# A change to a kernel

A Trainium2 kernel in raw Bass. Each change is traced through the code before it is run; then its result is given, and at the end why.

## The inputs

From the reference program:

~~~python
kernel_name = 'mk_gnn_preln_d4_gnn_r64_3d1b52'
~~~

The reference program's inputs, by name, type and shape:

~~~text
x: float32 [100000, 64]
src: int32 [50000]
dst: int32 [50000]
edge_attr_64: float32 [50000, 64]
L0_gnn_W3: float32 [128, 64]
L0_gnn_b3: float32 [128]
L0_gnn_W4: float32 [64, 128]
L0_gnn_b4: float32 [64]
L1_gnn_W: float32 [64, 64]
L1_gnn_b: float32 [64]
L1_gnn_eps: float32 []
L2_gnn_attn_w: float32 [1, 128]
L2_gnn_temp: float32 [9]
~~~

## The kernel

This version passes the check below. Parts that the changes do not touch are left out, as marked.

~~~python
_N, _E, _D = 100000, 50000, 64
def _build(nc, x, src, dst, edge_attr, W3, b3, W4, b4, W1, b1, eps, attn_w, temp, out):
    import math
    from contextlib import ExitStack
    import concourse.bass as bass
    from concourse import mybir
    f32, f16, i32 = mybir.dt.float32, mybir.dt.float16, mybir.dt.int32
    ALU = mybir.AluOpType
    ACT = mybir.ActivationFunctionType
    AXX = mybir.AxisListType.X
    ds = bass.ds
    P = 128
    N, E, D = _N, _E, _D
    HID = W3.shape[0]
    CH = 14
    NCH = 28
    COLS = CH * NCH
    EP = P * COLS
    assert EP >= E and NCH % 2 == 0
    LASTP = E - (P - 1) * COLS
    assert 0 < LASTP <= COLS
    FC = COLS
    XC = COLS + 2
    AW = D + 3
    REG = EP + 1
    ZERO = EP
    TILE = P * CH
    NT = -(-N // TILE)
    assert NT % 2 == 0
    LOB = 1024
    NHI = -(-N // LOB)
    PAD = 1 << 20
    BIG = 1 << 22
    NEG = -1e38
    LN_EPS = 1e-5
    LEAK = 0.01
# ... lines 37 to 40 left out
    ctx = ExitStack()
    with ctx:
        def sb(name, shape, dt=f32):
            return ctx.enter_context(nc.sbuf_tensor(name, shape, dt))
        def sem(name):
            return ctx.enter_context(nc.semaphore(name))
        def dram(name, shape, dt=f32):
            return nc.dram_tensor(name, shape, dt, kind="Internal").ap()
        tab_a = dram("tab_a", [N + EP, D])
        tab_b = dram("tab_b", [N + EP, D])
        tab_c = dram("tab_c", [N + EP, D])
        tab_d = dram("tab_d", [N + REG, AW])
        tab_e = dram("tab_e", [N + REG, D])
# ... lines 54 to 58 left out
        X = sb("X", [P, XC, D])
# ... lines 60 to 76 left out
        after = sb("after", [P, COLS])
        dinv = sb("dinv", [P, XC])
# ... lines 79 to 91 left out
        F_DST, F_SEAT, F_TAB, F_SEAT_W, F_TAB_W, F_OUT = range(6)
# ... lines 93 to 99 left out
        w3T = sb("w3T", [P, HID])
        w4T = sb("w4T", [HID, D])
        w1T = sb("w1T", [P, D])
        b3c = sb("b3c", [HID, 1])
        b4b = sb("b4b", [P, D])
        b1b = sb("b1b", [P, D])
        eps1 = sb("eps1", [P, 1])
        attn = sb("attn", [P, 2 * D])
        tempb = sb("tempb", [P, K2 + 1])
        mixb = sb("mixb", [P, K3 + 1])
# ... lines 110 to 112 left out
        G = sb("G", [P, 2, CH, AW])
# ... lines 114 to 116 left out
        xin = sb("xin", [P, 2, CH, D])
        own = xin
        SL = 2 * CH * D
# ... lines 120 to 123 left out
        U = shared[0:HID, 0:SL].rearrange("p (h q n) -> p h q n", h=2, q=CH // 2)
        ea = shared[:, SL:2 * SL].rearrange("p (s j f) -> p s j f", s=2, j=CH)
        DT = shared[:, 2 * SL:2 * SL + 2 * P].rearrange("p (a b) -> p a b", a=2)
        ET = shared[:, 2 * SL + 2 * P:2 * SL + 4 * P].rearrange("p (a b) -> p a b", a=2)
        carry = sb("carry", [P, AW])
        agg = sb("agg", [P, CH, D])
# ... lines 130 to 132 left out
        rowsA = sb("rowsA", [P, CH, D])
        rowsB = sb("rowsB", [P, CH, D])
        rowsC = sb("rowsC", [P, CH, D])
        rowsD = sb("rowsD", [P, CH, AW])
        rowsE = sb("rowsE", [P, CH, D])
        hT = sb("hT", [P, CH // 2, P])
# ... lines 139 to 143 left out
        FR = sb("FR", [P, 2, AW])
        fown = sb("fown", [P, 2, D])
        TF = sb("TF", [P, P + 1])
        IT = sb("IT", [P, P])
        MF = sb("MF", [P, P + 1])
# ... lines 149 to 152 left out
        iota16 = half[:, 0:LOB]
        hot_lo = half[:, LOB:3 * LOB].rearrange("p (a b) -> p a b", a=2)
        hot_hi = half[:, 3 * LOB:3 * LOB + 2 * P].rearrange("p (a b) -> p a b", a=2)
        iotaN = lookI[:, :, 3].bitcast(i32)
        placeI = idxC
        TR = ctx.enter_context(nc.psum_tensor("TR", [P, 1024], f32))
        HP = ctx.enter_context(nc.psum_tensor("HP", [P, 4, 512], f32))
        MI = ctx.enter_context(nc.psum_tensor("MI", [P, 512], f32))
        HI = HP[:, 0:2, :]
        iotas = sem("iotas")
        cleared = sem("cleared")
# ... lines 164 to 167 left out
        dve_step = sem("dve_step")
# ... lines 169 to 189 left out
        x_loaded = [sem("x_loaded0"), sem("x_loaded1")]
        out_stored = [sem("out_stored0"), sem("out_stored1")]
        rows_ready = sem("rows_ready")
        stored = {k: sem(f"stored_{k}") for k in "abcde"}
        var_ready = sem("var_ready")
        sd_ready = sem("sd_ready")
        dif_ready = sem("dif_ready")
        exp_ready = sem("exp_ready")
        mixed_ready = sem("mixed_ready")
        rowsT_ready = sem("rowsT_ready")
        rowsT_copied = sem("rowsT_copied")
        hid_ready = sem("hid_ready")
        hid_copied = sem("hid_copied")
        conv_ready = sem("conv_ready")
        to_turn = sem("to_turn")
        turned = sem("turned")
        f_gathered = sem("f_gathered")
        f_ready = sem("f_ready")
        f_stored = sem("f_stored")
        step_done = sem("step_done")
        final_ready = [sem("final_ready0"), sem("final_ready1")]
# ... lines 211 to 213 left out
        class Reached:
            def __init__(self, eng, name):
                self.eng, self.reg = eng, eng.alloc_register(name)
                eng.reg_mov(self.reg, 0)
            def more(self, n):
                self.eng.reg_add(self.reg, self.reg, n)
                return self.reg
            def skip(self, n):
                self.eng.reg_add(self.reg, self.reg, n)
        sp_waited, pool_waited, pe_waited = sem("sp_waited"), sem("pool_waited"), sem("pe_waited")
        def cols(t, c, n=CH):
            return t[:, ds(c * n, n)]
        def seats(table, first, c):
            return table[first:first + EP, :].rearrange("(p j) f -> p j f", p=P)[:, ds(c * CH, CH), :]
        def nodes(table, first):
            return table[ds(first, TILE), :].rearrange("(p j) f -> p j f", p=P)
        def wide(t, n=D):
            return t.unsqueeze(2).to_broadcast([t.shape[0], t.shape[1], n])
        def flat_rows(t, R):
            return t.unsqueeze(1).to_broadcast([P, R, t.shape[1]])
        TILES = [t * TILE for t in range(NT - 1)] + [N - TILE]
        block = ctx.enter_context(nc.Block())
        @block.sync
        def _(sp):
            r_used = [Reached(sp, f"sp_used{s}") for s in (0, 1)]
# ... lines 239 to 246 left out
            for t, v in ((b4b, b4), (b1b, b1), (tempb, temp)):
                sp.dma_start(t[:, :], v.unsqueeze(0).to_broadcast([P, t.shape[1]])).then_inc(loaded, 16)
            sp.dma_start(eps1[:, :], eps.unsqueeze(0).to_broadcast([P, 1])).then_inc(loaded, 16)
            sp.dma_start(attn[:, :], attn_w.to_broadcast([P, 2 * D])).then_inc(loaded, 16)
            sp.wait_ge(cleared, 1)
            B = P - 1
# ... lines 253 to 274 left out
            with sp.Fori(0, NT // 2 - 1) as i:
                for s in (0, 1):
                    sp.wait_ge(out_stored[s], r_out[s].reg)
                    sp.sem_inc(sp_waited, 1)
                    r_out[s].skip(16)
                    sp.dma_start(xin[:, s, :, :], nodes(x, (2 * i + s) * TILE)).then_inc(x_loaded[s], 16)
            for s in (0, 1):
                sp.wait_ge(out_stored[s], r_out[s].reg)
                sp.sem_inc(sp_waited, 1)
                r_out[s].skip(16)
                sp.dma_start(xin[:, s, :, :], nodes(x, TILES[NT - 2 + s])).then_inc(x_loaded[s], 16)
            for s in (0, 1):
                sp.wait_ge(out_stored[s], r_out[s].reg)
                sp.sem_inc(sp_waited, 1)
            r_fs = Reached(sp, "sp_fs")
            r_st = {k: Reached(sp, f"sp_stored_{k}") for k in "abc"}
            for k, t in (("a", tab_a), ("b", tab_b), ("c", tab_c)):
                if k == "c":
                    sp.wait_ge(ea_padded, 32)
                sp.wait_ge(stored[k], r_st[k].more(16 * (NCH + NT)))
                sp.sem_inc(sp_waited, 1)
                sp.wait_ge(f_stored, r_fs.more(16))
                sp.sem_inc(sp_waited, 1)
                with sp.Fori(0, NCH // 2) as i:
                    for s in (0, 1):
                        c = 2 * i + s
                        sp.wait_ge(used[s], r_used[s].reg)
                        sp.sem_inc(sp_waited, 1)
                        r_used[s].skip(1)
# ... lines 304 to 314 left out
        def _(pool):
# ... lines 316 to 328 left out
            def last_row(table):
                pool.reg_add(bound, zero, table.shape[0] - 1)
            def gather(to, table, index, s):
                pool.indirect_dma_start(to, None, table, bass.IndirectOffsetOnAxis(ap=index, axis=0),
                                        bounds_check=bound, oob_is_err=False).then_inc(s, 16)
            def scatter(table, index, frm, s):
                pool.indirect_dma_start(table, bass.IndirectOffsetOnAxis(ap=index, axis=0), frm, None,
                                        bounds_check=bound, oob_is_err=False).then_inc(s, 16)
# ... lines 337 to 407 left out
            def sweep(table, idx, W, done=gathered):
                with pool.Fori(0, NCH // 2) as i:
                    for s in (0, 1):
                        pool.wait_ge(used[s], r_used[s].reg)
                        pool.sem_inc(pool_waited, 1)
                        r_used[s].skip(1)
                        pool.wait_ge(raw_stored[s], r_raw[s].reg)
                        pool.sem_inc(pool_waited, 1)
                        r_raw[s].skip(16)
                        pool.tensor_copy(idxs[:, s, :], cols(idx, 2 * i + s)).then_inc(pool_step, 1)
                        pool.wait_ge(pool_step, r_step.more(1))
                        pool.sem_inc(pool_waited, 1)
                        last_row(table)
                        for j in range(CH):
                            gather(G[:, s, j, 0:W], table, idxs[:, s, j:j + 1], done[s])
            def front_sums(table, col, W):
                for s in (0, 1):
                    pool.wait_ge(raw_stored[s], r_raw[s].reg)
                    pool.sem_inc(pool_waited, 1)
                last_row(table)
                gather(FR[:, 0, 0:W], table, fidx[:, col:col + 1], f_gathered)
            def front_rows(table, col, frm):
                pool.wait_ge(f_ready, r_fr.more(1))
                pool.sem_inc(pool_waited, 1)
                last_row(table)
                scatter(table, fidx[:, col:col + 1], frm, f_stored)
                pool.wait_ge(f_stored, r_fs.more(16))
                pool.sem_inc(pool_waited, 1)
            r_fs.skip(0)
            r_stored = {k: Reached(pool, f"pool_stored_{k}") for k in "abcde"}
            front_rows(tab_a, F_TAB_W, rowsA[:, 0, :])
            pool.wait_ge(stored["a"], r_stored["a"].more(16 * (NCH + NT)))
            pool.sem_inc(pool_waited, 1)
            sweep(tab_a, idxA, D)
            front_sums(raw, F_SEAT, D)
            front_rows(tab_b, F_TAB_W, rowsB[:, 0, :])
            pool.wait_ge(stored["b"], r_stored["b"].more(16 * (NCH + NT)))
            pool.sem_inc(pool_waited, 1)
            sweep(tab_b, idxA, D)
            front_sums(raw, F_SEAT, D)
            front_rows(tab_c, F_TAB_W, rowsC[:, 0, :])
            pool.wait_ge(stored["c"], r_stored["c"].more(16 * (NCH + NT)))
            pool.sem_inc(pool_waited, 1)
            sweep(tab_c, idxA, D)
            front_sums(raw, F_SEAT, D)
            front_rows(tab_d, F_TAB_W, rowsD[:, 0, :])
            pool.wait_ge(stored["d"], r_stored["d"].more(16 * (NCH + NT)))
            pool.sem_inc(pool_waited, 1)
            pool.wait_ge(zeros_stored, 64)
            pool.wait_ge(step_done, r_sd.more(1))
# ... lines 458 to 465 left out
                front_sums(tab_d, F_TAB, AW)
                front_rows(tab_d, F_TAB_W, FR[:, 0, :])
            front_rows(tab_e, F_TAB_W, rowsE[:, 0, :])
            pool.wait_ge(stored["e"], r_stored["e"].more(16 * (NCH + NT)))
            pool.sem_inc(pool_waited, 1)
            pool.wait_ge(step_done, r_sd.more(1))
            pool.sem_inc(pool_waited, 1)
# ... lines 473 to 481 left out
            for s in (0, 1):
                pool.wait_ge(out_stored[s], 16 * NT // 2)
            r_fin = [Reached(pool, f"pool_fin{s}") for s in (0, 1)]
            last_row(out)
            with pool.Fori(0, NCH // 2) as i:
                for s in (0, 1):
                    pool.wait_ge(final_ready[s], r_fin[s].more(1))
                    pool.sem_inc(pool_waited, 1)
                    pool.wait_ge(scattered[s], r_sc[s].reg)
                    pool.sem_inc(pool_waited, 1)
                    r_sc[s].skip(16 * CH)
# ... lines 493 to 499 left out
            for s in (0, 1):
                pool.wait_ge(scattered[s], r_sc[s].reg)
                pool.sem_inc(pool_waited, 1)
            pool.wait_ge(final_stored, 16)
            pool.wait_ge(look_stored, 16)
        @block.scalar
        def _(act):
# ... lines 507 to 512 left out
            def root(R):
                act.wait_ge(var_ready, r_var.more(1))
                nc.scalar.activation(lnw[:, 4, 0:R], lnw[:, 3, 0:R], ACT.Sqrt, bias=lneps[:, 0:1],
                                     scale=1.0 / D).then_inc(sd_ready, 1)
            def turn_copy(R):
                act.wait_ge(rowsT_ready, r_rt.more(1))
                q = R // 2
                for a, b in ((0, min(q, 4)), (4, q)):
                    if b > a:
                        last = nc.scalar.activation(hT[:, a:b, :].rearrange("p a b -> p (a b)"),
                                                    TR[:, a * P:b * P], ACT.Copy)
                last.then_inc(rowsT_copied, 1)
            def hidden(R):
                turn_copy(R)
                act.wait_ge(hid_ready, r_hid.more(1))
                q = R // 2
                for h in (0, 1):
                    for g, (a, b) in enumerate(((0, min(q, 4)), (4, q))):
                        if b > a:
                            last = nc.scalar.activation(U[:, h, a:b, :].rearrange("p a b -> p (a b)"),
                                                        HP[:, 2 * h + g, 0:(b - a) * P], ACT.Relu,
                                                        bias=b3c[:, 0:1])
                last.then_inc(hid_copied, 1)
            def store_rows(to, frm, s):
                act.wait_ge(rows_ready, r_rows.more(1))
                act.dma_start(to, frm).then_inc(s, 16)
            def store_raw(to, s, W):
                act.wait_ge(raw_ready, r_raw.more(1))
                act.dma_start(to, G[:, s, :, 0:W]).then_inc(raw_stored[s], 16)
            def exps():
                act.wait_ge(dif_ready, r_dif.more(1))
                nc.scalar.activation(expd[:, :], dif[:, :], ACT.Exp).then_inc(exp_ready, 1)
# ... lines 545 to 552 left out
                root(CH)
                store_rows(seats(tab_a, N, c), rowsA[:, :, :], stored["a"])
            root(2)
            def dense(s, first):
                root(CH)
                store_rows(nodes(tab_a, first), rowsA[:, :, :], stored["a"])
                hidden(CH)
                store_rows(nodes(tab_b, first), rowsB[:, :, :], stored["b"])
                root(CH)
                store_rows(nodes(tab_c, first), rowsC[:, :, :], stored["c"])
                turn_copy(CH)
                root(CH)
                store_rows(nodes(tab_d, first), rowsD[:, :, :], stored["d"])
                root(CH)
                store_rows(nodes(tab_e, first), rowsE[:, :, :], stored["e"])
                store_rows(nodes(out, first), xin[:, s, :, :], out_stored[s])
            with act.Fori(0, NT // 2 - 1) as i:
                for s in (0, 1):
                    dense(s, (2 * i + s) * TILE)
            dense(0, TILES[NT - 2])
            act.wait_ge(out_stored[0], 16 * NT // 2)
            dense(1, TILES[NT - 1])
            with act.Fori(0, NCH // 2) as i:
                for s in (0, 1):
                    store_raw(seats(raw, 0, 2 * i + s), s, D)
# ... lines 578 to 614 left out
        def _(pe):
# ... lines 616 to 619 left out
            r_turn = Reached(pe, "pe_turn")
            r_hot = Reached(pe, "pe_hot")
            r_hu = Reached(pe, "pe_hu")
            def turn(rows, R):
                for q in range(R // 2):
                    last = nc.tensor.transpose(TR[:, q * P:(q + 1) * P],
                                               rows[:, 2 * q:2 * q + 2, :].rearrange("p a b -> p (a b)"),
                                               ident[:, :])
                last.then_inc(rowsT_ready, 1)
                pe.wait_ge(rowsT_copied, r_rt.more(1))
                pe.sem_inc(pe_waited, 1)
            def hidden(rows, R):
                turn(rows, R)
                q = R // 2
                for h in (0, 1):
                    for g, (a, b) in enumerate(((0, min(q, 4)), (4, q))):
                        if b > a:
                            last = nc.tensor.matmul(HP[:, 2 * h + g, 0:(b - a) * P],
                                                    w3T[h * D:(h + 1) * D, :],
                                                    hT[h * D:(h + 1) * D, a:b, :].rearrange("p a b -> p (a b)"),
                                                    start=True, stop=True)
                last.then_inc(hid_ready, 1)
                pe.wait_ge(hid_copied, r_hid.more(1))
                pe.sem_inc(pe_waited, 1)
                for r in range(R):
                    last = nc.tensor.matmul(TR[:, r * D:(r + 1) * D], U[:, r % 2, r // 2, :], w4T[:, :],
                                            start=True, stop=True)
                last.then_inc(conv_ready, 1)
            def linear(rows, R):
                turn(rows, R)
                for r in range(R):
                    h = r % 2
                    at = h * 512 + r // 2 * D
                    last = nc.tensor.matmul(TR[:, at:at + D], hT[h * D:(h + 1) * D, r // 2, :],
                                            w1T[h * D:(h + 1) * D, :], start=True, stop=True)
                last.then_inc(conv_ready, 1)
            def turn_one(to, frm, n):
                pe.wait_ge(to_turn, r_turn.more(1))
                pe.sem_inc(pe_waited, 1)
                nc.tensor.transpose(to, frm, ident[0:n, 0:n]).then_inc(turned, 1)
            pe.wait_ge(iotas, 1)
            pe.wait_ge(loaded, 16 * 20)
# ... lines 662 to 670 left out
            with pe.Fori(0, NCH):
                pe.wait_ge(hist_used, r_hu.reg)
                pe.sem_inc(pe_waited, 1)
                r_hu.skip(1)
                for j in range(CH):
                    pe.wait_ge(hot_ready, r_hot.more(1))
                    pe.sem_inc(pe_waited, 1)
                    for h in (0, 1):
                        last = nc.tensor.matmul(HI[0:NHI, h, :], hot_hi[:, j % 2, 0:NHI],
                                                hot_lo[:, j % 2, h * 512:(h + 1) * 512],
                                                start=(j == 0), stop=(j == CH - 1))
                    last.then_inc(hot_used, 1)
            pe.wait_ge(wcopied, 1)
            r_rows.skip(NCH)
            with pe.Fori(0, NT):
                pe.wait_ge(rows_ready, r_rows.more(1))
                pe.sem_inc(pe_waited, 1)
                hidden(rowsA, CH)
                r_rows.skip(5)
                pe.wait_ge(mixed_ready, r_mix.more(1))
                pe.sem_inc(pe_waited, 1)
                linear(agg, CH)
            def carry_turns(W):
                turn_one(MI[0:W, 0:P], carry[:, 0:W], P)
                turn_one(MI[:, 128:128 + W], IT[0:W, :], W)
            with pe.Fori(0, NCH):
                pe.wait_ge(mixed_ready, r_mix.more(1))
                pe.sem_inc(pe_waited, 1)
                hidden(agg, CH)
            carry_turns(D)
            pe.wait_ge(mixed_ready, r_mix.more(1))
            pe.sem_inc(pe_waited, 1)
            hidden(agg, 2)
            carry_turns(D)
            with pe.Fori(0, NCH):
                pe.wait_ge(mixed_ready, r_mix.more(1))
                pe.sem_inc(pe_waited, 1)
                linear(agg, CH)
            carry_turns(D)
            pe.wait_ge(mixed_ready, r_mix.more(1))
            pe.sem_inc(pe_waited, 1)
            linear(agg, 2)
            def spread_turns():
                turn_one(MI[0:1, 0:P], fm[:, 0:1], P)
                turn_one(MI[:, 128:129], row[:, 1, 0:P], 1)
# ... lines 716 to 725 left out
        def _(dve):
# ... lines 727 to 741 left out
            def nth():
                steps[0] += 1
                return steps[0]
            def fresh():
                dve.sem_clear(dve_step)
                steps[0] = 0
# ... lines 748 to 794 left out
            def at_front(to, arr):
                v.tensor_tensor(tmpA[:, :], front[:, :], arr, ALU.mult).then_inc(dve_step, 1)
                dve.wait_ge(dve_step, nth())
                v.tensor_reduce(to, tmpA[:, :], AXX, ALU.add).then_inc(dve_step, 1)
                dve.wait_ge(dve_step, nth())
# ... lines 800 to 826 left out
            dve.wait_ge(weightsT, 1)
            v.tensor_copy(w3T[:, :], TR[:, 0:P])
            v.tensor_copy(w4T[:, :], TR[:, P:P + D])
            v.tensor_copy(w1T[:, :], TR[:, 2 * P:2 * P + D]).then_inc(dve_step, 1)
            dve.wait_ge(dve_step, nth())
            dve.sem_inc(wcopied, 1)
            def to_pe():
                dve.sem_inc(to_turn, 1)
                dve.wait_ge(turned, r_turned.more(1))
# ... lines 836 to 841 left out
            to_pe()
            v.tensor_copy(allcT[:, :], MI[:, 0:P]).then_inc(dve_step, 1)
            dve.wait_ge(dve_step, nth())
            to_pe()
            v.tensor_copy(noendT[:, :], MI[0:1, 0:P]).then_inc(dve_step, 1)
            dve.wait_ge(dve_step, nth())
            v.memset(row[:, :, :], 0.0)
# ... lines 849 to 854 left out
            to_pe()
            v.tensor_tensor_scan(row[:, 0, 1:P + 1], allcT[0:1, :], MI[0:1, 0:P], 0.0, ALU.mult, ALU.add).then_inc(dve_step, 1)
            dve.wait_ge(dve_step, nth())
            v.tensor_tensor(row[:, 1, 0:P], row[:, 0, 0:P], c0T[0:1, :], ALU.mult).then_inc(dve_step, 1)
            dve.wait_ge(dve_step, nth())
            to_pe()
            v.tensor_copy(fm[:, 1:2], MI[:, 128:129]).then_inc(dve_step, 1)
            dve.wait_ge(dve_step, nth())
            v.scalar_tensor_tensor(tmpA[:, :], front[:, :], fm[:, 1:2], tmpA[:, :], ALU.mult, ALU.add).then_inc(dve_step, 1)
# ... lines 864 to 915 left out
            def norm(xr, to, R):
                m_sum, m_dif, m2, var, sd, rs = (lnw[:, k, 0:R] for k in range(6))
                for r in range(R):
                    last = v.bn_stats(st[:, r, :], xr[:, r, :])
                last.then_inc(dve_step, 1)
                dve.wait_ge(dve_step, nth())
                v.tensor_tensor(m_sum, st[:, 0:R, 1], st[:, 0:R, 4], ALU.add)
                v.tensor_tensor(m2, st[:, 0:R, 2], st[:, 0:R, 5], ALU.add)
                v.tensor_tensor(m_dif, st[:, 0:R, 1], st[:, 0:R, 4], ALU.subtract).then_inc(dve_step, 1)
                dve.wait_ge(dve_step, nth())
                v.tensor_tensor(m_dif, m_dif, m_dif, ALU.mult).then_inc(dve_step, 1)
                dve.wait_ge(dve_step, nth())
                v.scalar_tensor_tensor(var, m_dif, D / 4.0, m2, ALU.mult, ALU.add).then_inc(dve_step, 1)
                dve.wait_ge(dve_step, nth())
                dve.sem_inc(var_ready, 1)
                v.scalar_tensor_tensor(xm[:, 0:R, :], wide(m_sum), -0.5, xr, ALU.mult, ALU.add)
                dve.wait_ge(sd_ready, r_sd.more(1))
                v.reciprocal(rs, sd).then_inc(dve_step, 1)
                dve.wait_ge(dve_step, nth())
                v.scalar_tensor_tensor(to, xm[:, 0:R, :], 0.0, wide(rs), ALU.max, ALU.mult).then_inc(dve_step, 1)
                dve.wait_ge(dve_step, nth())
            def xcols(c):
                return X[:, ds(c * CH, CH), :]
            def attention_row(to, xr, R):
                for k in (0, 1):
                    v.tensor_tensor(xm[:, 0:R, :], to[:, :, 0:D], flat_rows(attn[:, k * D:(k + 1) * D], R),
                                    ALU.mult).then_inc(dve_step, 1)
                    dve.wait_ge(dve_step, nth())
                    v.tensor_reduce(to[:, :, D + k:D + k + 1], xm[:, 0:R, :], AXX, ALU.add).then_inc(dve_step, 1)
                    dve.wait_ge(dve_step, nth())
                v.scalar_tensor_tensor(xr, to[:, :, 0:D], tempb[:, 0:1], xr, ALU.mult, ALU.add).then_inc(dve_step, 1)
                dve.wait_ge(dve_step, nth())
            def stage_a(xr, dv, R, ready):
                norm(xr, rowsA[:, 0:R, :], R)
                v.tensor_tensor(rowsA[:, 0:R, :], rowsA[:, 0:R, :], wide(dv), ALU.mult).then_inc(dve_step, 1)
                dve.wait_ge(dve_step, nth())
                dve.sem_inc(ready, 1)
# ... lines 953 to 956 left out
            with dve.Fori(0, NCH) as c:
                fresh()
                v.tensor_copy(chn[:, 0, :], dinv[:, ds(c * CH, CH)]).then_inc(dve_step, 1)
                dve.wait_ge(dve_step, nth())
                dve.wait_ge(stored["a"], r_stored["a"].reg)
                r_stored["a"].skip(16)
                stage_a(xcols(c), chn[:, 0, :], CH, rows_ready)
            dve.wait_ge(stored["a"], r_stored["a"].reg)
            stage_a(X[:, FC:XC, :], dinv[:, FC:XC], 2, f_ready)
            dve.wait_ge(f_stored, r_fs.more(16))
            v.tensor_copy(fown[:, :, :], rowsA[:, 0:2, :]).then_inc(dve_step, 1)
            dve.wait_ge(dve_step, nth())
            def dense(s):
                xs = xin[:, s, :, :]
                conv = TR[:, 0:CH * D].rearrange("p (a b) -> p a b", b=D)
                dve.wait_ge(x_loaded[s], r_xl[s].more(16))
                dve.wait_ge(stored["a"], r_stored["a"].reg)
                r_stored["a"].skip(16)
                norm(xs, rowsA[:, :, :], CH)
                dve.sem_inc(rows_ready, 1)
                dve.wait_ge(stored["b"], r_stored["b"].reg)
                r_stored["b"].skip(16)
                dve.wait_ge(conv_ready, r_conv.more(1))
                v.tensor_copy(rowsB[:, :, :], conv)
                v.tensor_tensor(agg[:, :, :], conv, flat_rows(b4b[:, :], CH), ALU.add).then_inc(dve_step, 1)
                dve.wait_ge(dve_step, nth())
                dve.sem_inc(rows_ready, 1)
                v.tensor_tensor(xs, xs, agg[:, :, :], ALU.add).then_inc(dve_step, 1)
                dve.wait_ge(dve_step, nth())
                dve.wait_ge(stored["c"], r_stored["c"].reg)
                r_stored["c"].skip(16)
                norm(xs, rowsC[:, :, :], CH)
                dve.sem_inc(rows_ready, 1)
                v.tensor_scalar(agg[:, :, :], rowsC[:, :, :], eps1[:, 0:1], None, ALU.mult).then_inc(dve_step, 1)
                dve.wait_ge(dve_step, nth())
                dve.sem_inc(mixed_ready, 1)
                stage_d(xs, CH, rows_ready)
                dve.wait_ge(stored["e"], r_stored["e"].reg)
                r_stored["e"].skip(16)
                stage_e(xs, CH, rows_ready)
                dve.sem_inc(rows_ready, 1)
            def stage_d(xr, R, ready):
                q = R // 2
                conv = TR[:, :].rearrange("p (h q f) -> p q h f", h=2, f=D)[:, 0:q, :, :]
                bias = b1b[:, :].unsqueeze(1).unsqueeze(1).to_broadcast([P, q, 2, D])
                dve.wait_ge(conv_ready, r_conv.more(1))
                v.tensor_tensor(agg[:, 0:R, :].rearrange("p (q h) f -> p q h f", h=2), conv, bias,
                                ALU.add).then_inc(dve_step, 1)
                dve.wait_ge(dve_step, nth())
                v.scalar_tensor_tensor(xr, agg[:, 0:R, :], 0.0, xr, ALU.max, ALU.add).then_inc(dve_step, 1)
                dve.wait_ge(dve_step, nth())
                dve.wait_ge(stored["d"], r_stored["d"].reg)
                if ready is rows_ready:
                    r_stored["d"].skip(16)
                norm(xr, rowsD[:, 0:R, 0:D], R)
                attention_row(rowsD[:, 0:R, :], xr, R)
                dve.sem_inc(ready, 1)
            def stage_e(xr, R, ready):
                norm(xr, rowsE[:, 0:R, :], R)
                v.scalar_tensor_tensor(xr, rowsE[:, 0:R, :], mixb[:, 0:1], xr, ALU.mult, ALU.add).then_inc(dve_step, 1)
                dve.wait_ge(dve_step, nth())
                dve.sem_inc(ready, 1)
            with dve.Fori(0, NT // 2):
                fresh()
                for s in (0, 1):
                    dense(s)
            dve.wait_ge(look_done, 1)
            v.tensor_scalar(tmpA[:, :], idxA[:, :], float(N), None, ALU.is_ge).then_inc(dve_step, 1)
            dve.wait_ge(dve_step, nth())
# ... lines 1026 to 1033 left out
            def begin():
                v.memset(carry[:, :], 0.0).then_inc(dve_step, 1)
                dve.wait_ge(dve_step, nth())
            def chain(s, W, go):
                for j in range(CH):
                    before = carry[:, 0:W] if j == 0 else G[:, s, j - 1, 0:W]
                    v.scalar_tensor_tensor(G[:, s, j, 0:W], before, go[:, j:j + 1], G[:, s, j, 0:W],
                                           ALU.mult, ALU.add).then_inc(dve_step, 1)
                    dve.wait_ge(dve_step, nth())
                dve.sem_inc(raw_ready, 1)
                v.tensor_copy(carry[:, 0:W], G[:, s, CH - 1, 0:W]).then_inc(dve_step, 1)
                dve.wait_ge(dve_step, nth())
            def carry_in(W):
                to_pe()
                v.memset(TF[0:W, 0:1], 0.0)
                v.tensor_tensor_scan(TF[0:W, 1:P + 1], allcT[0:W, :], MI[0:W, 0:P], 0.0,
                                     ALU.mult, ALU.add).then_inc(dve_step, 1)
                dve.wait_ge(dve_step, nth())
                v.tensor_tensor(IT[0:W, :], TF[0:W, 0:P], c0T[0:W, :], ALU.mult).then_inc(dve_step, 1)
                dve.wait_ge(dve_step, nth())
                to_pe()
                dve.wait_ge(f_gathered, r_fg.more(16))
                v.tensor_tensor(FR[:, 0, 0:W], FR[:, 0, 0:W], MI[:, 128:128 + W], ALU.add).then_inc(dve_step, 1)
                dve.wait_ge(dve_step, nth())
            def stage_b(m, o, dv, R, ready, s=None):
# ... lines 1059 to 1179 left out
            def seats_only():
                v.tensor_scalar(idxC[:, :], seatf[:, :], float(N), None, ALU.add).then_inc(dve_step, 1)
                dve.wait_ge(dve_step, nth())
                dve.sem_inc(step_done, 1)
# ... lines 1184 to 1374 left out
_ARGS = ["x", "src", "dst", "edge_attr_64", "L0_gnn_W3", "L0_gnn_b3", "L0_gnn_W4", "L0_gnn_b4",
         "L1_gnn_W", "L1_gnn_b", "L1_gnn_eps", "L2_gnn_attn_w", "L2_gnn_temp"]
def kernel(**inputs):
# ... lines 1378 to 1383 left out
    for name in _ARGS:
# ... lines 1385 to 1388 left out
        args.append(nc.dram_tensor(f"in_{name}", a.shape, mybir.dt.from_np(a.dtype), kind="ExternalInput").ap())
    out = nc.dram_tensor("out", [_N, _D], mybir.dt.float32, kind="ExternalOutput").ap()
# ... lines 1391 to 1394 left out
~~~

## The check

Each version is built for the chip and then run in the instruction-level simulator with its race detector on. The run must end, and the outputs must be finite and agree with the reference within bounds. A version can fail by a data race, a semaphore race, a deadlock, NaN or inf, wrong values, a read of memory that it has not written, or a refusal by the build. The simulator fills memory that was never written with NaN and refuses most reads of bytes that still belong to an earlier tile.

## Change 1, to the kernel above

~~~diff
--- before.py
+++ after.py
@@ -100,6 +100,7 @@
         w3T = sb("w3T", [P, HID])
         w4T = sb("w4T", [HID, D])
         w1T = sb("w1T", [P, D])
+        w1Te = sb("w1Te", [P, D])
         b3c = sb("b3c", [HID, 1])
         b4b = sb("b4b", [P, D])
         b1b = sb("b1b", [P, D])
@@ -153,11 +154,15 @@
         iota16 = half[:, 0:LOB]
         hot_lo = half[:, LOB:3 * LOB].rearrange("p (a b) -> p a b", a=2)
         hot_hi = half[:, 3 * LOB:3 * LOB + 2 * P].rearrange("p (a b) -> p a b", a=2)
+        row_ac = [rowsA, rowsC]
+        row_be = [rowsB, rowsE]
+        row_d = [rowsD, G[:, 0, :, :]]
         iotaN = lookI[:, :, 3].bitcast(i32)
         placeI = idxC
         TR = ctx.enter_context(nc.psum_tensor("TR", [P, 1024], f32))
         HP = ctx.enter_context(nc.psum_tensor("HP", [P, 4, 512], f32))
-        MI = ctx.enter_context(nc.psum_tensor("MI", [P, 512], f32))
+        TR1 = ctx.enter_context(nc.psum_tensor("TR1", [P, 1024], f32))
+        MI = HP[:, 3, :]
         HI = HP[:, 0:2, :]
         iotas = sem("iotas")
         cleared = sem("cleared")
@@ -191,6 +196,7 @@
         out_stored = [sem("out_stored0"), sem("out_stored1")]
         rows_ready = sem("rows_ready")
         stored = {k: sem(f"stored_{k}") for k in "abcde"}
+        dense_stored = {k: [sem(f"dense_{k}0"), sem(f"dense_{k}1")] for k in "abcde"}
         var_ready = sem("var_ready")
         sd_ready = sem("sd_ready")
         dif_ready = sem("dif_ready")
@@ -201,9 +207,11 @@
         hid_ready = sem("hid_ready")
         hid_copied = sem("hid_copied")
         conv_ready = sem("conv_ready")
+        conv_copied = sem("conv_copied")
         to_turn = sem("to_turn")
         turned = sem("turned")
         f_gathered = sem("f_gathered")
+        f_rows = sem("f_rows")
         f_ready = sem("f_ready")
         f_stored = sem("f_stored")
         step_done = sem("step_done")
@@ -232,6 +240,7 @@
         def flat_rows(t, R):
             return t.unsqueeze(1).to_broadcast([P, R, t.shape[1]])
         TILES = [t * TILE for t in range(NT - 1)] + [N - TILE]
+        TR_OF = [TR, TR1]
         block = ctx.enter_context(nc.Block())
         @block.sync
         def _(sp):
@@ -291,7 +300,7 @@
             for k, t in (("a", tab_a), ("b", tab_b), ("c", tab_c)):
                 if k == "c":
                     sp.wait_ge(ea_padded, 32)
-                sp.wait_ge(stored[k], r_st[k].more(16 * (NCH + NT)))
+                sp.wait_ge(stored[k], r_st[k].more(16 * NCH))
                 sp.sem_inc(sp_waited, 1)
                 sp.wait_ge(f_stored, r_fs.more(16))
                 sp.sem_inc(sp_waited, 1)
@@ -435,23 +444,37 @@
                 pool.sem_inc(pool_waited, 1)
             r_fs.skip(0)
             r_stored = {k: Reached(pool, f"pool_stored_{k}") for k in "abcde"}
-            front_rows(tab_a, F_TAB_W, rowsA[:, 0, :])
-            pool.wait_ge(stored["a"], r_stored["a"].more(16 * (NCH + NT)))
+            front_rows(tab_a, F_TAB_W, fown[:, 0, :])
+            pool.wait_ge(stored["a"], r_stored["a"].more(16 * NCH))
+            pool.sem_inc(pool_waited, 1)
+            pool.wait_ge(dense_stored["a"][0], 16 * NT // 2)
+            pool.wait_ge(dense_stored["a"][1], 16 * NT // 2)
+            pool.sem_inc(pool_waited, 1)
+            pool.wait_ge(dense_stored["d"][1], 16 * NT // 2)
             pool.sem_inc(pool_waited, 1)
             sweep(tab_a, idxA, D)
             front_sums(raw, F_SEAT, D)
             front_rows(tab_b, F_TAB_W, rowsB[:, 0, :])
-            pool.wait_ge(stored["b"], r_stored["b"].more(16 * (NCH + NT)))
+            pool.wait_ge(stored["b"], r_stored["b"].more(16 * NCH))
+            pool.sem_inc(pool_waited, 1)
+            pool.wait_ge(dense_stored["b"][0], 16 * NT // 2)
+            pool.wait_ge(dense_stored["b"][1], 16 * NT // 2)
             pool.sem_inc(pool_waited, 1)
             sweep(tab_b, idxA, D)
             front_sums(raw, F_SEAT, D)
             front_rows(tab_c, F_TAB_W, rowsC[:, 0, :])
-            pool.wait_ge(stored["c"], r_stored["c"].more(16 * (NCH + NT)))
+            pool.wait_ge(stored["c"], r_stored["c"].more(16 * NCH))
+            pool.sem_inc(pool_waited, 1)
+            pool.wait_ge(dense_stored["c"][0], 16 * NT // 2)
+            pool.wait_ge(dense_stored["c"][1], 16 * NT // 2)
             pool.sem_inc(pool_waited, 1)
             sweep(tab_c, idxA, D)
             front_sums(raw, F_SEAT, D)
             front_rows(tab_d, F_TAB_W, rowsD[:, 0, :])
-            pool.wait_ge(stored["d"], r_stored["d"].more(16 * (NCH + NT)))
+            pool.wait_ge(stored["d"], r_stored["d"].more(16 * NCH))
+            pool.sem_inc(pool_waited, 1)
+            pool.wait_ge(dense_stored["d"][0], 16 * NT // 2)
+            pool.wait_ge(dense_stored["d"][1], 16 * NT // 2)
             pool.sem_inc(pool_waited, 1)
             pool.wait_ge(zeros_stored, 64)
             pool.wait_ge(step_done, r_sd.more(1))
@@ -466,7 +489,10 @@
                 front_sums(tab_d, F_TAB, AW)
                 front_rows(tab_d, F_TAB_W, FR[:, 0, :])
             front_rows(tab_e, F_TAB_W, rowsE[:, 0, :])
-            pool.wait_ge(stored["e"], r_stored["e"].more(16 * (NCH + NT)))
+            pool.wait_ge(stored["e"], r_stored["e"].more(16 * NCH))
+            pool.sem_inc(pool_waited, 1)
+            pool.wait_ge(dense_stored["e"][0], 16 * NT // 2)
+            pool.wait_ge(dense_stored["e"][1], 16 * NT // 2)
             pool.sem_inc(pool_waited, 1)
             pool.wait_ge(step_done, r_sd.more(1))
             pool.sem_inc(pool_waited, 1)
@@ -514,16 +540,15 @@
                 act.wait_ge(var_ready, r_var.more(1))
                 nc.scalar.activation(lnw[:, 4, 0:R], lnw[:, 3, 0:R], ACT.Sqrt, bias=lneps[:, 0:1],
                                      scale=1.0 / D).then_inc(sd_ready, 1)
-            def turn_copy(R):
+            def turn_copy(R, T=TR):
                 act.wait_ge(rowsT_ready, r_rt.more(1))
                 q = R // 2
                 for a, b in ((0, min(q, 4)), (4, q)):
                     if b > a:
                         last = nc.scalar.activation(hT[:, a:b, :].rearrange("p a b -> p (a b)"),
-                                                    TR[:, a * P:b * P], ACT.Copy)
+                                                    T[:, a * P:b * P], ACT.Copy)
                 last.then_inc(rowsT_copied, 1)
-            def hidden(R):
-                turn_copy(R)
+            def hidden_relu(R):
                 act.wait_ge(hid_ready, r_hid.more(1))
                 q = R // 2
                 for h in (0, 1):
@@ -533,6 +558,9 @@
                                                         HP[:, 2 * h + g, 0:(b - a) * P], ACT.Relu,
                                                         bias=b3c[:, 0:1])
                 last.then_inc(hid_copied, 1)
+            def hidden(R):
+                turn_copy(R)
+                hidden_relu(R)
             def store_rows(to, frm, s):
                 act.wait_ge(rows_ready, r_rows.more(1))
                 act.dma_start(to, frm).then_inc(s, 16)
@@ -553,25 +581,64 @@
                 root(CH)
                 store_rows(seats(tab_a, N, c), rowsA[:, :, :], stored["a"])
             root(2)
-            def dense(s, first):
+            r_be = [Reached(act, f"act_be{s}") for s in (0, 1)]
+            r_conv = Reached(act, "act_conv")
+            r_cc = Reached(act, "act_cc")
+            def conv_rows(s):
+                act.wait_ge(dense_stored["e"][s], r_be[s].reg)
+                r_be[s].skip(16)
+                act.wait_ge(conv_ready, r_conv.more(1))
+                nc.scalar.activation(row_be[s][:, :, :].rearrange("p a b -> p (a b)"),
+                                     TR_OF[s][:, 0:CH * D], ACT.Copy).then_inc(conv_copied, 1)
+                act.wait_ge(conv_copied, r_cc.more(1))
+            def dense_a(s, first):
                 root(CH)
-                store_rows(nodes(tab_a, first), rowsA[:, :, :], stored["a"])
-                hidden(CH)
-                store_rows(nodes(tab_b, first), rowsB[:, :, :], stored["b"])
+                store_rows(nodes(tab_a, first), row_ac[s][:, :, :], dense_stored["a"][s])
+                turn_copy(CH, TR_OF[s])
+            def dense_c(s, first):
                 root(CH)
-                store_rows(nodes(tab_c, first), rowsC[:, :, :], stored["c"])
-                turn_copy(CH)
+                store_rows(nodes(tab_c, first), row_ac[s][:, :, :], dense_stored["c"][s])
+                turn_copy(CH, TR_OF[s])
+                r_conv.skip(1)
+            def dense_de(s, first, o, first_o):
                 root(CH)
-                store_rows(nodes(tab_d, first), rowsD[:, :, :], stored["d"])
+                if o is not None:
+                    hidden_relu(CH)
+                store_rows(nodes(tab_d, first), row_d[s][:, :, :], dense_stored["d"][s])
                 root(CH)
-                store_rows(nodes(tab_e, first), rowsE[:, :, :], stored["e"])
-                store_rows(nodes(out, first), xin[:, s, :, :], out_stored[s])
-            with act.Fori(0, NT // 2 - 1) as i:
-                for s in (0, 1):
-                    dense(s, (2 * i + s) * TILE)
-            dense(0, TILES[NT - 2])
+                if o is not None:
+                    conv_rows(o)
+                    act.dma_start(nodes(tab_b, first_o), row_be[o][:, :, :]).then_inc(dense_stored["b"][o], 16)
+                store_rows(nodes(tab_e, first), row_be[s][:, :, :], dense_stored["e"][s])
+                act.dma_start(nodes(out, first), xin[:, s, :, :]).then_inc(out_stored[s], 16)
+            dense_a(0, TILES[0])
+            hidden_relu(CH)
+            conv_rows(0)
+            act.dma_start(nodes(tab_b, TILES[0]), row_be[0][:, :, :]).then_inc(dense_stored["b"][0], 16)
+            dense_c(0, TILES[0])
+            dense_a(1, TILES[1])
+            dense_de(0, TILES[0], 1, TILES[1])
+            dense_c(1, TILES[1])
+            with act.Fori(1, NT // 2 - 1) as i:
+                dense_a(0, 2 * i * TILE)
+                dense_de(1, (2 * i - 1) * TILE, 0, 2 * i * TILE)
+                dense_c(0, 2 * i * TILE)
+                dense_a(1, (2 * i + 1) * TILE)
+                dense_de(0, 2 * i * TILE, 1, (2 * i + 1) * TILE)
+                dense_c(1, (2 * i + 1) * TILE)
+            dense_a(0, TILES[NT - 2])
+            dense_de(1, TILES[NT - 3], 0, TILES[NT - 2])
+            dense_c(0, TILES[NT - 2])
+            act.wait_ge(dense_stored["a"][0], 16 * NT // 2)
+            act.wait_ge(dense_stored["b"][0], 16 * NT // 2)
+            dense_a(1, TILES[NT - 1])
+            dense_de(0, TILES[NT - 2], 1, TILES[NT - 1])
+            act.wait_ge(dense_stored["c"][0], 16 * NT // 2)
+            dense_c(1, TILES[NT - 1])
+            act.wait_ge(dense_stored["d"][0], 16 * NT // 2)
+            act.wait_ge(dense_stored["e"][0], 16 * NT // 2)
             act.wait_ge(out_stored[0], 16 * NT // 2)
-            dense(1, TILES[NT - 1])
+            dense_de(1, TILES[NT - 1], None, None)
             with act.Fori(0, NCH // 2) as i:
                 for s in (0, 1):
                     store_raw(seats(raw, 0, 2 * i + s), s, D)
@@ -620,16 +687,16 @@
             r_turn = Reached(pe, "pe_turn")
             r_hot = Reached(pe, "pe_hot")
             r_hu = Reached(pe, "pe_hu")
-            def turn(rows, R):
+            def turn(rows, R, T=TR):
                 for q in range(R // 2):
-                    last = nc.tensor.transpose(TR[:, q * P:(q + 1) * P],
+                    last = nc.tensor.transpose(T[:, q * P:(q + 1) * P],
                                                rows[:, 2 * q:2 * q + 2, :].rearrange("p a b -> p (a b)"),
                                                ident[:, :])
                 last.then_inc(rowsT_ready, 1)
                 pe.wait_ge(rowsT_copied, r_rt.more(1))
                 pe.sem_inc(pe_waited, 1)
-            def hidden(rows, R):
-                turn(rows, R)
+            def hidden(rows, R, T=TR):
+                turn(rows, R, T)
                 q = R // 2
                 for h in (0, 1):
                     for g, (a, b) in enumerate(((0, min(q, 4)), (4, q))):
@@ -642,16 +709,16 @@
                 pe.wait_ge(hid_copied, r_hid.more(1))
                 pe.sem_inc(pe_waited, 1)
                 for r in range(R):
-                    last = nc.tensor.matmul(TR[:, r * D:(r + 1) * D], U[:, r % 2, r // 2, :], w4T[:, :],
+                    last = nc.tensor.matmul(T[:, r * D:(r + 1) * D], U[:, r % 2, r // 2, :], w4T[:, :],
                                             start=True, stop=True)
                 last.then_inc(conv_ready, 1)
-            def linear(rows, R):
-                turn(rows, R)
+            def linear(rows, R, T=TR, w=w1T):
+                turn(rows, R, T)
                 for r in range(R):
                     h = r % 2
                     at = h * 512 + r // 2 * D
-                    last = nc.tensor.matmul(TR[:, at:at + D], hT[h * D:(h + 1) * D, r // 2, :],
-                                            w1T[h * D:(h + 1) * D, :], start=True, stop=True)
+                    last = nc.tensor.matmul(T[:, at:at + D], hT[h * D:(h + 1) * D, r // 2, :],
+                                            w[h * D:(h + 1) * D, :], start=True, stop=True)
                 last.then_inc(conv_ready, 1)
             def turn_one(to, frm, n):
                 pe.wait_ge(to_turn, r_turn.more(1))
@@ -682,14 +749,26 @@
                     last.then_inc(hot_used, 1)
             pe.wait_ge(wcopied, 1)
             r_rows.skip(NCH)
-            with pe.Fori(0, NT):
+            def dense_products(s):
                 pe.wait_ge(rows_ready, r_rows.more(1))
                 pe.sem_inc(pe_waited, 1)
-                hidden(rowsA, CH)
-                r_rows.skip(5)
-                pe.wait_ge(mixed_ready, r_mix.more(1))
+                hidden(row_ac[s], CH, TR_OF[s])
+            def dense_linear(s):
+                pe.wait_ge(rows_ready, r_rows.more(1))
                 pe.sem_inc(pe_waited, 1)
-                linear(agg, CH)
+                linear(row_ac[s], CH, TR_OF[s], w1Te)
+            dense_products(0)
+            dense_linear(0)
+            dense_products(1)
+            r_rows.skip(2)
+            dense_linear(1)
+            with pe.Fori(0, NT // 2 - 1):
+                dense_products(0)
+                r_rows.skip(2)
+                dense_linear(0)
+                dense_products(1)
+                r_rows.skip(2)
+                dense_linear(1)
             def carry_turns(W):
                 turn_one(MI[0:W, 0:P], carry[:, 0:W], P)
                 turn_one(MI[:, 128:128 + W], IT[0:W, :], W)
@@ -827,7 +906,8 @@
             dve.wait_ge(weightsT, 1)
             v.tensor_copy(w3T[:, :], TR[:, 0:P])
             v.tensor_copy(w4T[:, :], TR[:, P:P + D])
-            v.tensor_copy(w1T[:, :], TR[:, 2 * P:2 * P + D]).then_inc(dve_step, 1)
+            v.tensor_copy(w1T[:, :], TR[:, 2 * P:2 * P + D])
+            v.tensor_scalar(w1Te[:, :], TR[:, 2 * P:2 * P + D], eps1[:, 0:1], None, ALU.mult).then_inc(dve_step, 1)
             dve.wait_ge(dve_step, nth())
             dve.sem_inc(wcopied, 1)
             def to_pe():
@@ -962,42 +1042,44 @@
                 r_stored["a"].skip(16)
                 stage_a(xcols(c), chn[:, 0, :], CH, rows_ready)
             dve.wait_ge(stored["a"], r_stored["a"].reg)
-            stage_a(X[:, FC:XC, :], dinv[:, FC:XC], 2, f_ready)
-            dve.wait_ge(f_stored, r_fs.more(16))
+            stage_a(X[:, FC:XC, :], dinv[:, FC:XC], 2, f_rows)
             v.tensor_copy(fown[:, :, :], rowsA[:, 0:2, :]).then_inc(dve_step, 1)
             dve.wait_ge(dve_step, nth())
-            def dense(s):
+            dve.sem_inc(f_ready, 1)
+            r_cc = Reached(dve, "dve_cc")
+            def dense_a(s):
+                dve.wait_ge(x_loaded[s], r_xl[s].more(16))
+                dve.wait_ge(dense_stored["c"][s], r_dc[s].reg)
+                r_dc[s].skip(16)
+                norm(xin[:, s, :, :], row_ac[s][:, :, :], CH)
+                dve.sem_inc(rows_ready, 1)
+            def dense_c(s):
                 xs = xin[:, s, :, :]
-                conv = TR[:, 0:CH * D].rearrange("p (a b) -> p a b", b=D)
-                dve.wait_ge(x_loaded[s], r_xl[s].more(16))
-                dve.wait_ge(stored["a"], r_stored["a"].reg)
-                r_stored["a"].skip(16)
-                norm(xs, rowsA[:, :, :], CH)
+                r_conv.skip(1)
+                dve.wait_ge(conv_copied, r_cc.more(1))
+                v.tensor_tensor(agg[:, :, :], row_be[s][:, :, :], flat_rows(b4b[:, :], CH), ALU.add).then_inc(dve_step, 1)
+                dve.wait_ge(dve_step, nth())
+                v.tensor_tensor(xs, xs, agg[:, :, :], ALU.add).then_inc(dve_step, 1)
+                dve.wait_ge(dve_step, nth())
+                dve.wait_ge(dense_stored["a"][s], r_da[s].more(16))
+                norm(xs, row_ac[s][:, :, :], CH)
                 dve.sem_inc(rows_ready, 1)
-                dve.wait_ge(stored["b"], r_stored["b"].reg)
-                r_stored["b"].skip(16)
-                dve.wait_ge(conv_ready, r_conv.more(1))
-                v.tensor_copy(rowsB[:, :, :], conv)
-                v.tensor_tensor(agg[:, :, :], conv, flat_rows(b4b[:, :], CH), ALU.add).then_inc(dve_step, 1)
-                dve.wait_ge(dve_step, nth())
+            def dense_de(s):
+                xs = xin[:, s, :, :]
+                after_linear(xs, CH, TR_OF[s])
+                dve.wait_ge(dense_stored["d"][s], r_dd[s].reg)
+                r_dd[s].skip(16)
+                norm(xs, row_d[s][:, :, 0:D], CH)
+                attention_row(row_d[s][:, :, :], xs, CH)
                 dve.sem_inc(rows_ready, 1)
-                v.tensor_tensor(xs, xs, agg[:, :, :], ALU.add).then_inc(dve_step, 1)
-                dve.wait_ge(dve_step, nth())
-                dve.wait_ge(stored["c"], r_stored["c"].reg)
-                r_stored["c"].skip(16)
-                norm(xs, rowsC[:, :, :], CH)
+                dve.wait_ge(dense_stored["b"][s], r_db[s].more(16))
+                norm(xs, row_be[s][:, :, :], CH)
+                v.scalar_tensor_tensor(xs, row_be[s][:, :, :], mixb[:, 0:1], xs, ALU.mult, ALU.add).then_inc(dve_step, 1)
+                dve.wait_ge(dve_step, nth())
                 dve.sem_inc(rows_ready, 1)
-                v.tensor_scalar(agg[:, :, :], rowsC[:, :, :], eps1[:, 0:1], None, ALU.mult).then_inc(dve_step, 1)
-                dve.wait_ge(dve_step, nth())
-                dve.sem_inc(mixed_ready, 1)
-                stage_d(xs, CH, rows_ready)
-                dve.wait_ge(stored["e"], r_stored["e"].reg)
-                r_stored["e"].skip(16)
-                stage_e(xs, CH, rows_ready)
-                dve.sem_inc(rows_ready, 1)
-            def stage_d(xr, R, ready):
+            def after_linear(xr, R, T=TR):
                 q = R // 2
-                conv = TR[:, :].rearrange("p (h q f) -> p q h f", h=2, f=D)[:, 0:q, :, :]
+                conv = T[:, :].rearrange("p (h q f) -> p q h f", h=2, f=D)[:, 0:q, :, :]
                 bias = b1b[:, :].unsqueeze(1).unsqueeze(1).to_broadcast([P, q, 2, D])
                 dve.wait_ge(conv_ready, r_conv.more(1))
                 v.tensor_tensor(agg[:, 0:R, :].rearrange("p (q h) f -> p q h f", h=2), conv, bias,
@@ -1005,6 +1087,8 @@
                 dve.wait_ge(dve_step, nth())
                 v.scalar_tensor_tensor(xr, agg[:, 0:R, :], 0.0, xr, ALU.max, ALU.add).then_inc(dve_step, 1)
                 dve.wait_ge(dve_step, nth())
+            def stage_d(xr, R, ready):
+                after_linear(xr, R)
                 dve.wait_ge(stored["d"], r_stored["d"].reg)
                 if ready is rows_ready:
                     r_stored["d"].skip(16)
@@ -1016,10 +1100,24 @@
                 v.scalar_tensor_tensor(xr, rowsE[:, 0:R, :], mixb[:, 0:1], xr, ALU.mult, ALU.add).then_inc(dve_step, 1)
                 dve.wait_ge(dve_step, nth())
                 dve.sem_inc(ready, 1)
-            with dve.Fori(0, NT // 2):
+            r_da, r_db, r_dc, r_dd = ([Reached(dve, f"dve_dense_{k}{s}") for s in (0, 1)] for k in "abcd")
+            v.memset(row_d[1][:, :, AW - 1:AW], 1.0).then_inc(dve_step, 1)
+            dve.wait_ge(dve_step, nth())
+            dense_a(0)
+            dense_c(0)
+            dense_a(1)
+            dense_de(0)
+            dense_c(1)
+            with dve.Fori(0, NT // 2 - 1):
                 fresh()
-                for s in (0, 1):
-                    dense(s)
+                dense_a(0)
+                dense_de(1)
+                dense_c(0)
+                dense_a(1)
+                dense_de(0)
+                dense_c(1)
+            dense_de(1)
+            dve.wait_ge(f_stored, r_fs.more(16))
             dve.wait_ge(look_done, 1)
             v.tensor_scalar(tmpA[:, :], idxA[:, :], float(N), None, ALU.is_ge).then_inc(dve_step, 1)
             dve.wait_ge(dve_step, nth())
~~~

### Trace

1. The hunks, in order.
 - `w1Te`: new [128,64] f32 SBUF tensor, 256 B per partition.
 - `row_ac`, `row_be`, `row_d`: new names for rowsA/C, rowsB/E, rowsD and `G[:, 0]`. PSUM gains `TR1`; `MI` becomes HP bank 3.
 - Semaphores `dense_stored[k][s]`, `conv_copied`, `f_rows`.
 - SP and Pool: `stored[k]` now counts only NCH seat stores; Pool also waits on `dense_stored`; the first front row comes from `fown`.
 - Scalar: `dense` split into `dense_a/c/de` with two tiles interleaved; `conv_rows` evacuates PSUM.
 - PE: `T` and `w` parameters and a new order, with no `mixed_ready` in dense.
 - DVE: writes `w1Te`, follows the new order, splits `after_linear` from `stage_d`, sets a ones column in `G[:, 0]`, and takes its `f_stored` wait after dense.

2. Space. TR is 4 KiB (2 banks), HP 4 banks, TR1 2 banks: 8 banks, 16 KiB. The former total was 7. SBUF grows by 256 B. PSUM is exactly full among the printed tensors.

3. Does MI in HP bank 3 collide with `hidden`? Bank 3 is `2*h+g` with h=1, g=1, written only when q>4. PE waits `hid_copied` before leaving `hidden`, so Relu reads end before `carry_turns`. `hidden(agg, 2)` has q=1 and uses banks 0 and 2. Early MI reads on DVE are followed by `dve.wait_ge(dve_step, nth())`, and dense products need a later `rows_ready`. HI is banks 0 and 1. No overlap appears.

4. Trip counts: TILE=1792, NT=56, 28 tiles per parity. DVE order: a0, c0, a1, de0, c1; 27 trips of a0, de1, c0, a1, de0, c1; then de1. Parity 0 and parity 1 both get 28 of each. Scalar: prologue the same, `Fori(1, 27)` gives 26 trips, and the printed tail is the 27th plus the last `dense_de(1, ..., None, None)`. The counts agree.

5. `rows_ready`, relative to the seat stores: a0=1, c0=2, a1=3, d0=4, e0=5, c1=6. PE waits 1, 2, 3, skips 2, waits 6. First loop trip: a0=7, d1=8, e1=9, c0=10, a1=11, d0=12, e0=13, c1=14; PE waits 7, 10, 11, 14. A middle trip repeats with +8. Scalar's `store_rows` takes a, c, a, d, e, c in the same order. Removing the second increment after stage e matches the direct `act.dma_start(nodes(out, first), ...)`: the awaited e increment follows the awaited update of xs.

6. `conv_ready`: products0=1, linear0=2, products1=3, linear1=4, then 5, 6, 7, 8. DVE skips 1, waits 2, skips 3, waits 4. Scalar waits 1, skips 2, waits 3, skips 4, waits 5. The thresholds select the right products.

7. Can the interleave deadlock? In Scalar's `dense_de(0, ., 1, .)`, root needs DVE's d variance, which needs linear0; its turn copy is in the earlier `dense_c(0)`. `hidden_relu` needs products1, whose copy is in the earlier `dense_a(1)`. DVE then waits `dense_stored["b"][0]`, already issued. Second root follows, then `conv_rows(1)`, which waits only for an earlier e store. DVE's `dense_c(1)` waits `conv_copied` 2, given there. In the first loop trip `dense_de(1)` waits b[1]=16, issued in the preceding `dense_de(0)`. No cycle.

8. Buffer reuse in the loop. `row_ac[s]`: c overwrites a after `conv_copied` (PE has read a) and a[s]; the next a waits c[s] (0, 16, ..., 432) and follows `after_linear`, so PE has read c. `row_be[s]`: Scalar waits e[s], DVE waits b[s]. `row_d[s]`: waits d[s]. TR_OF[s]: the convolution is copied before c is ready, and linear output is read before the next a. `agg` now belongs to DVE alone in dense. One store at a time is pending on each of these semaphores.

9. `conv_rows` reads 896 f32 across two banks. Multiple-bank reads by one instruction are allowed by the Trainium skill's advanced engine details, and the write is to SBUF. `act.wait_ge(conv_copied, r_cc.more(1))` precedes the DMA.

10. `w1Te`: PSUM tensor plus SBUF [P,1] pointer, legal. Scaling weights by the broadcast eps equals scaling the activations. DVE reaches this after `weightsT`, and PE had waited all `loaded` before turning weights. Whether eps1 is still adjusted by unprinted DVE lines cannot be seen. `wcopied` follows an awaited step.

11. Front rows: rowsA is copied to `fown` and awaited, then `f_ready`. rowsA can be overwritten while Pool scatters from `fown`. DVE waits `f_stored` before edge work. `f_rows` has no waiter and needs none.

12. The last tile starts at N-1792 and overlaps tile 54 in DRAM. Scalar waits a[0], b[0] before `dense_a(1)`, c[0] before `dense_c(1)`, and d[0], e[0], out[0] before the last `dense_de`. Every overlapping parity-0 store is finished first.

13. Edge phase: stage bodies partly left out. DVE's `stored` thresholds for b to e no longer include dense stores, so what protects the rows? rowsB was last read by e[0], rowsD by d[0]: Scalar waits both before the root that lets DVE's last `dense_de(1)` proceed. `G[:, 0]`: Pool waits d[1]=448 before its first sweep. The ones column is rewritten by no dense write, since attention fills columns 64 and 65 only.

14. rowsC is last read by c[1] store 28 and rowsE by e[1] store 28. Pool's waits on these come after `front_rows(tab_c)` and `front_rows(tab_e)`, thus after the rows are rewritten. Is there another order? c[1] is issued on Scalar before d[1], and Pool's d[1] wait precedes the sweep feeding DVE. e[1] precedes out[1] on Scalar, and SP waits out[1]=448 before edge loads. Each has 128 partitions outermost, so k=16. The Trainium skill's DMA page says a semaphore increment lands only after every earlier write from that SDMA engine, across its queues; full counts of later 16-engine stores therefore cover the earlier ones. Plain issue order alone would not. The chip is covered, though a detector demanding a direct wait could object.

15. DRAM reads: SP reads only seat rows, covered by 16*28 and by its `f_stored` wait for the front rows. Pool's first sweep of each of tab_a to tab_e waits seat stores and both dense parities of its table at 448. Old xin readers are closed by SP's out_stored waits.

16. Forecast: pass. The riskiest access is the edge-phase rewrite of rowsC and rowsE, closed by d[1] and out[1] completing later on the same 16 engines. A data race there is the leading alternative, followed by an unseen alias of G or an unseen eps1 adjustment.

Verdict before the run: it passes the check (chance of passing: 64 in 100).

### Result

The version passed the check.

## Why change 1 passed

A near version failed with a data race:

~~~text
PsumBankConflict: PSUM bank conflict (core 0): Activation READ(TR) and the earlier DVE READ(TR) both use PSUM bank 0, partitions 0-31, and nothing orders them: the earlier instruction is DVE instruction #1668 and engine Activation is only synchronized with DVE instructions through #1667.
Prior Instruction I-3206 : DVE TensorTensor wait:S[conv_ready]>=R[DVE_dve_conv] out=[dt.float32@agg_set:[[896, 128], [1, 896]]] in=[dt.float32@TR_set:[[1024, 128], [1, 896]], dt.float32@b4b_set:[[64, 128], [0, 14], [1, 64]]] op=AluOpType.add  update:S[dve_step]++1
[cut]
~~~

From that version to this one:

~~~diff
--- before.py
+++ after.py
@@ -750,5 +750,4 @@
             pe.wait_ge(wcopied, 1)
             r_rows.skip(NCH)
-            r_cc = Reached(pe, "pe_cc")
             def dense_products(s):
                 pe.wait_ge(rows_ready, r_rows.more(1))
@@ -757,6 +756,4 @@
             def dense_linear(s):
                 pe.wait_ge(rows_ready, r_rows.more(1))
-                pe.sem_inc(pe_waited, 1)
-                pe.wait_ge(conv_copied, r_cc.more(1))
                 pe.sem_inc(pe_waited, 1)
                 linear(row_ac[s], CH, TR_OF[s], w1Te)
@@ -1050,4 +1047,5 @@
             dve.wait_ge(dve_step, nth())
             dve.sem_inc(f_ready, 1)
+            r_cc = Reached(dve, "dve_cc")
             def dense_a(s):
                 dve.wait_ge(x_loaded[s], r_xl[s].more(16))
@@ -1058,7 +1056,7 @@
             def dense_c(s):
                 xs = xin[:, s, :, :]
-                conv = TR_OF[s][:, 0:CH * D].rearrange("p (a b) -> p a b", b=D)
-                dve.wait_ge(conv_ready, r_conv.more(1))
-                v.tensor_tensor(agg[:, :, :], conv, flat_rows(b4b[:, :], CH), ALU.add).then_inc(dve_step, 1)
+                r_conv.skip(1)
+                dve.wait_ge(conv_copied, r_cc.more(1))
+                v.tensor_tensor(agg[:, :, :], row_be[s][:, :, :], flat_rows(b4b[:, :], CH), ALU.add).then_inc(dve_step, 1)
                 dve.wait_ge(dve_step, nth())
                 v.tensor_tensor(xs, xs, agg[:, :, :], ALU.add).then_inc(dve_step, 1)
~~~

The near version broke at the new convolution evacuation. `conv_rows` lets Activation read `TR_OF[s][:, 0:CH * D]` after `conv_ready`. The near version's DVE waited on that same `conv_ready` and read the same bytes into `agg`, so one PE increment released both engines.

The message names Activation READ(TR) against the earlier DVE READ(TR), bank 0, partitions 0-31. It names the DVE TensorTensor that waits on `conv_ready`; the Activation side is likely the `conv_rows` copy.

In the passing version DVE only does `r_conv.skip(1)`, then `dve.wait_ge(conv_copied, r_cc.more(1))`, and reads `row_be[s]` in SBUF. The convolution in TR has one reader, and that wait also makes the SBUF copy complete before DVE reads it. PE no longer waits on `conv_copied`: its c `rows_ready` is incremented by DVE after that wait, so PE cannot overwrite TR early.

The deciding rule, that two different engines must not access one bank and quadrant at once, two reads included, comes from the message and from the Trainium skill's PSUM page. That page measured ScalarE and VectorE reads colliding on trn2. The near version on a chip: not run.

The trace in hindsight. Steps 6 and 8 decided it: DVE skips the convolution's `conv_ready`, and "the convolution is copied before c is ready". Neither asked whether Activation and DVE could read TR together, which is where the near version failed.

Step 7 is false in "`conv_rows(1)`, which waits only for an earlier e store": it also waits on `conv_ready` and on its own `conv_copied`. The cycle check still holds, since both are met by earlier PE and Activation work.

The recounted 28 tiles per parity, 448 and 8 banks hold. Steps 10 and 13 rested partly on left-out lines. For the checker, the pass settles the doubts over eps1, aliases of G and the rowsC and rowsE rewrite. It settles nothing about the chip.

To carry over. When PSUM evacuation moves to another engine, check every other reader of that bank: two readers released by one PE semaphore can collide unless the second waits for the first's completion or reads the SBUF copy.
